# A change to a kernel

A Trainium2 kernel in raw Bass. Each change is traced through the code before it is run; then its result is given, and at the end why.

## The inputs

From the reference program:

~~~python
kernel_name = 'mk_lm_tower_d1_tok_ids2048_r4_e46c6d'
~~~

The reference program's inputs, by name, type and shape:

~~~text
x: int32 [16, 256]
L0_tok_emb_table: float32 [128, 512]
L0_tok_norm_weight: float32 [512]
L0_tok_proj_weight: float32 [512, 512]
L0_attn_Wq: float32 [512, 512]
L0_attn_Wk: float32 [512, 512]
L0_attn_Wv: float32 [512, 512]
L0_attn_Wo: float32 [512, 512]
L0_attn_gamma: float32 [32]
L0_attn_beta: float32 [32]
L0_ffn_SU_ug: float32 [512]
L0_ffn_SU_dp: float32 [2048]
L0_ffn_Wscale_ug: float32 [4096]
L0_ffn_Wscale_dp: float32 [512]
L0_ffn_W_up: float32 [2048, 512]
L0_ffn_W_gate: float32 [2048, 512]
L0_ffn_W_down: float32 [512, 2048]
~~~

## The kernel

This version passes the check below. Parts that the changes do not touch are left out, as marked.

~~~python
from contextlib import ExitStack
import concourse.bass as bass
from concourse import mybir
ALU = mybir.AluOpType
ACT = mybir.ActivationFunctionType
AX = mybir.AxisListType
F32 = mybir.dt.float32
F16 = mybir.dt.float16
I32 = mybir.dt.int32
U32 = mybir.dt.uint32
P = 128
SLOTS = 32
W_TOP = 2.0 ** 12
V_TOP = 2.0 ** 10
A_TOP = 2.0 ** 10
# ... lines 16 to 33 stand in the diff
WO_AT = (18, 20, 22, 24)
X_LOW_AT = (20, 22, 24, 26)
X_MIX_AT = (23, 25, 27, 29)
# ... lines 37 to 49 stand in the diff
    return down_splits(s - 1)[i:i + 1]
def first(n):
    return isinstance(n, int) and n == 0
def tower(nc, x, emb, norm_w, proj_w, wq, wk, wv, wo, gamma, beta, su_ug, su_dp, wsc_ug, wsc_dp,
          w_up, w_gate, w_down, c_square, c_half, c_column, out):
    VOCAB, D = emb.shape
    BATCH, SEQ = x.shape
    DH = gamma.shape[0]
    H = D // DH
    INTER = w_up.shape[0]
    DC = D // P
    FT = INTER // P
    T = 512
    NB = BATCH * SEQ // T
    QUADS = H // 4
    GROUPS = 2 * INTER // 512
    UNITS = GROUPS * DC
# ... lines 67 to 77 left out
    with ctx:
        def sb(name, shape, dt=F32):
            return ctx.enter_context(nc.sbuf_tensor(name, shape, dt))
        def sem(name):
            return ctx.enter_context(nc.semaphore(name))
        h_table = nc.dram_tensor("h_table", [VOCAB, D], F32, kind="Internal").ap()
        wgu = sb("wgu", [P, GROUPS, 4, 2, DC, P], F16)
# ... lines 85 to 87 left out
        wo_t = sb("wo_t", [P, 2, DC, D], F16)
        c16 = sb("c16", [P, 640], F16)
        ident16, cum0, cum1 = c16[:, 0:128], c16[:, 128:384], c16[:, 384:512]
        iota_row = c16[:, 512:640]
        hada16 = sb("hada16", [P, P], F16)
# ... lines 93 to 98 left out
        oT = sb("oT", [P, QUADS, 2, T], F16)
        prod = sb("prod", [P, 2, T])
        x_mid = prod[:, 0, :]
        xn16 = prod[:, 1, :].bitcast(F16)
# ... lines 103 to 111 left out
        x16 = sg[:, :].bitcast(F16).rearrange("p (l d) -> p l d", l=2)
# ... lines 113 to 119 left out
        ve = sb("ve", [P, 4])
        rstd = sb("rstd", [P, 4])
# ... lines 122 to 126 left out
        vn = sb("vn", [P, 16])
# ... lines 128 to 132 left out
        HID = [words(hid[:, i // 2, 8 * (i % 2):8 * (i % 2) + 8, :].rearrange("p a b -> p (a b)")) for i in range(4)]
        GU = [words(wgu[:, n, :, :, :, :].rearrange("p a b c d -> p (a b c d)")) for n in range(GROUPS)]
        WD = [words(wd[:, i, :, :, :, :].rearrange("p q a b c -> p (q a b c)")) for i in range(DC)]
        OT, XT = [words(t[:, :, :, :].rearrange("p a b c -> p (a b c)")) for t in (oT, xT)]
        P16 = words(p16[:, :, :, :].rearrange("p a b c -> p (a b c)"))
        H1A, late = [h1[:, i, :, :].rearrange("p a b -> p (a b)") for i in range(2)]
        small_raw = [v.rearrange("p (a b) -> p a b", a=4) for v in (XT, P16, H1A, HID[2], HID[3])]
# ... lines 140 to 145 left out
        raw = [v.rearrange("p (i d) -> p i d", i=4) for v in GU]
        gb, stat = cnt[:, 0:64], cnt[:, 64:192]
# ... lines 148 to 153 stand in the diff
        eb, eb2, ssd, st4, red, ssw = [late[:, 1920 + 16 * i:1936 + 16 * i] for i in range(6)]
        banks = [ctx.enter_context(nc.psum_tensor(f"bank{i}", [P, 512], F32)) for i in range(8)]
        GATE, UP = banks[0:2], banks[2:4]
        Y = banks[0:4]
        PICK = banks[4:6]
        COUNT = banks[7]
        HEADS = [banks[6 + i][:, 0:8 * (DH + 1)].rearrange("p (i d) -> p i d", d=DH + 1) for i in range(2)]
        WOUT = banks[6:8]
# ... lines 162 to 168 stand in the diff
        ids_land idc_land hrow_land stored
        dve_step pool_step
        emb_ss emb_n t_ready t_copied vt_ready vt_copied proj_ready tok_ready x1_ready qk_ready v_ready
# ... lines 172 to 178 stand in the diff
        heads_ready den_done rden_done o_done oh_done ol_done o_flipped oT_done
        wo_ready h1_done bn_done mv_done ve_done rstd_done xs_done xa_done xm_done xh_done xl_done
        flip_ready xc_done xhada_ready xThi_done xT_done
        gate_ready up_ready silu_done a_done ah_done al_done y_ready y_done y_last_done""".split()
        S = {n: sem(n) for n in names}
        def column(n):
            return 4 * (n // 2) + FT * (n % 2)
        def unit_place(u):
            return 2 * (u // 8) + u % 2, u // 2 % 4
        def unit_raw(x):
            if x < UNITS:
                n, i = unit_place(x)
                return raw[n][:, i, :]
            v = x - UNITS
            return WD[DOWN_ORDER[v // 4]][:, 512 * (v % 4):512 * (v % 4) + 512]
        def unit_scale(x):
            if x < UNITS:
                n, i = unit_place(x)
                return rn[:, column(n) + i:column(n) + i + 1]
            dt = DOWN_ORDER[(x - UNITS) // 4]
            return wsd_s[:, dt:dt + 1]
        def unit_home(x):
            if x < UNITS:
                n, i = unit_place(x)
# ... lines 203 to 210 stand in the diff
            return v[:, :].rearrange("p (w c) -> p w c", w=2)[:, :, 4 * g:4 * g + 4]
# ... lines 212 to 214 left out
        def _(sp):
# ... lines 216 to 245 left out
            def load_ids_rows(n):
                sp.wait_ge(S["c_land"], 16)
                sp.wait_ge(S["onehotT_ready"], n)
                nc.sync.dma_start(ids_b[:, :], x_rows[n:n + 1, :].broadcast_to([P, T])).then_inc(S["ids_land"], 16)
            def load_ids_columns(n):
                sp.wait_ge(S["c_land"], 16)
# ... lines 252 to 265 stand in the diff
                sp.wait_ge(S["ol_done"], QUADS * n + q + 1)
                nc.sync.dma_start_transpose(oT[:, q, :, :].rearrange("p l (m t) -> p (l m) t", t=P),
                                            o16.rearrange("p l d -> p (l d)")).then_inc(S["oT_land"], 16)
            def x_turn(n, m):
                sp.wait_ge(S["xl_done"], 4 * n + m + 1)
                sp.wait_ge(S["xhada_ready"], 4 * n + m)
                nc.sync.dma_start_transpose(xn16.rearrange("p (k t) -> p k t", t=P),
                                            x16.rearrange("p l d -> p (l d)")).then_inc(S["xn_land"], 16)
            def block_io(b):
# ... lines 275 to 279 left out
                for m in range(4):
# ... lines 281 to 285 left out
                    if m < 3:
                        sp.wait_ge(S["y_done"], 3 * b + m + 1)
                    else:
                        sp.wait_ge(S["y_last_done"], b + 1)
                    nc.sync.dma_start(out_rows[b, m, :, :], o_out[m][:, :]).then_inc(S["stored"], 16)
                    if b + 1 < NB and m < 3:
# ... lines 292 to 300 stand in the diff
                if s in SUMS_AT:
                    o_turn(1, SUMS_AT.index(s))
            for b in range(NB):
                block_io(b)
            sp.wait_ge(S["stored"], 16 * 4 * NB)
            sp.wait_ge(S["h_stored"], 16)
        @block.gpsimd
        def _(pool):
# ... lines 309 to 314 left out
            def power(dst, src):
                return nc.gpsimd.tensor_tensor(dst, src, mhalf[:, 0:src.shape[1]], ALU.pow)
            def pair_power(g):
                pool.wait_ge(S["gu_rn"], g + 1)
                nc.gpsimd.tensor_tensor(pair_columns(rn, g), pair_columns(ss, g),
                                        mhalf[:, 0:8].rearrange("p (w c) -> p w c", w=2), ALU.pow).then_inc(S["gu_pow"], 1)
            def bound_power(i):
                pool.wait_ge(S["bound_low"], i + 1)
                power(red[:, 8 + i:9 + i], red[:, 4 + i:5 + i]).then_inc(S["bound_pow"], 1)
# ... lines 324 to 340 left out
            first_rows()
# ... lines 342 to 353 stand in the diff
                    pool.wait_ge(S["ph_done"], H * n + h + 1)
                    pair_of_head = p_pair(n, h)
                    nc.gpsimd.tensor_tensor(pair_of_head[:, 1, h % 4, :], prod[:, h % 2, :], pair_of_head[:, 0, h % 4, :],
# ... lines 357 to 363 stand in the diff
                    nc.gpsimd.tensor_tensor(o16[:, 1, :], wide[:, :], o16[:, 0, :], ALU.subtract)\
                        .then_inc(S["ol_done"], 1)
                if s in ROWS_AT and not first(n):
# ... lines 367 to 373 left out
                if s in wo_at:
                    m = wo_at.index(s)
                    pool.wait_ge(S["ve_done"], 4 * n + m + 1)
                    power(rstd[:, m:m + 1], ve[:, m:m + 1]).then_inc(S["rstd_done"], 1)
            def feed(b, s):
                if s < FT:
# ... lines 380 to 400 stand in the diff
                feed(b, s)
                if s == 0:
# ... lines 403 to 410 stand in the diff
                product(1, s)
# ... lines 412 to 422 left out
        def _(dve):
# ... lines 424 to 435 left out
            def pair_norm(g):
                dve.wait_ge(S["gu_ss"], 8 * g + 8)
                nc.vector.tensor_scalar(pair_columns(ss, g), pair_columns(ss, g), TINY, None, ALU.max).then_inc(S["gu_rn"], 1)
            def pair_scale(g):
                dve.wait_ge(S["gu_pow"], g + 1)
                link(power_of_two(pair_columns(rnp, g), pair_columns(rn, g)))
# ... lines 442 to 451 stand in the diff
                    dve.wait_ge(S["d_ss"], k + 4)
# ... lines 453 to 464 left out
            def bound_low(i):
                dve.wait_ge(S["bound_sum"], i + 1)
                nc.vector.tensor_scalar(red[:, 4 + i:5 + i], SUMS[:, i:i + 1], TINY, None, ALU.max)\
                    .then_inc(S["bound_low"], 1)
# ... lines 469 to 481 left out
            def half_scale(i):
                dve.wait_ge(S["bound_pow"], i + 1)
                c, cu = slice(8 * i, 8 * i + 8), slice(FT + 8 * i, FT + 8 * i + 8)
                link(power_of_two(gl[:, 6 + i:7 + i], red[:, 8 + i:9 + i]))
                link(nc.vector.tensor_scalar(kap[:, c], sc[:, cu], gl[:, 6 + i:7 + i], 2.0 ** 15, ALU.mult, ALU.mult))
                link(nc.vector.tensor_tensor(kap[:, c], kap[:, c], su_d[:, c], ALU.mult))
# ... lines 488 to 518 left out
            nc.vector.tensor_copy(hada16[:, :], hada).then_inc(S["hada16_ready"], 1)
# ... lines 520 to 588 left out
            def wo_terms():
                dve.wait_ge(S["wo_sq"], 4)
                nc.vector.reduce_sum(st4[:, 4:5], st4[:, 0:4], AX.X)
                link(nc.vector.reduce_max(st4[:, 6:7], vn[:, 8:12], AX.X))
                nc.vector.tensor_tensor(st4[:, 5:6], st4[:, 6:7], st4[:, 6:7], ALU.mult).then_inc(S["wo_scale"], 1)
            def wo_total():
                dve.wait_ge(S["wo_sum"], 1)
                link(nc.vector.tensor_scalar(red[:, 0:1], SUMS[:, 0:1], TINY, None, ALU.max))
                nc.vector.tensor_tensor(red[:, 2:3], SUMS[:, 1:2], red[:, 0:1], ALU.mult).then_inc(S["wo_scale"], 1)
            def wo_fit():
                dve.wait_ge(S["wo_scale"], 3)
                link(power_of_two(gl[:, 2:3], red[:, 3:4]))
                link(nc.vector.tensor_scalar(vn[:, 0:4], vn[:, 8:12], gl[:, 2:3], 2.0 ** 15, ALU.mult, ALU.mult))
                link(nc.vector.reciprocal(gl[:, 4:5], gl[:, 2:3]))
# ... lines 603 to 609 stand in the diff
                    i = H * n + s
# ... lines 611 to 617 left out
            def head_rows(n, q):
                i = QUADS * n + q
                dve.wait_ge(S["heads_ready"], i + 1)
                for k in range(2):
                    z = HEADS[k][:, :, DH:DH + 1].rearrange("p (m h) a -> p m (h a)", m=2)
                    last = nc.vector.tensor_tensor(zr[:, 2 * k:2 * k + 2, :], z,
# ... lines 624 to 636 left out
            def x_low(n, m):
                dve.wait_ge(S["xh_done"], 4 * n + m + 1)
                nc.vector.scalar_tensor_tensor(x16[:, 1, :], wide[:, :], rstd[:, m:m + 1], x16[:, 0, :],
                                               ALU.mult, ALU.subtract).then_inc(S["xl_done"], 1)
            def xT_low(n, m):
                dve.wait_ge(S["xThi_done"], 4 * n + m + 1)
                c = slice(m * P, (m + 1) * P)
                nc.vector.tensor_tensor(xT[:, 1, :, c], PICK[1][:, :].rearrange("p (k t) -> p k t", t=P), xT[:, 0, :, c],
                                        ALU.subtract).then_inc(S["xT_done"], 1)
# ... lines 646 to 664 left out
                nc.vector.tensor_scalar(ve[:, m:m + 1], mv[:, 1:2], 1e-5, None, ALU.add).then_inc(S["ve_done"], 1)
# ... lines 666 to 673 left out
            def attend(n, s):
# ... lines 675 to 680 left out
                if s in WO_AT:
                    row_sum(n, WO_AT.index(s))
                    row_norm(n, WO_AT.index(s))
# ... lines 684 to 701 stand in the diff
                    dve.wait_ge(S["silu_done"], i + 1)
# ... lines 703 to 707 left out
            def finish(b, m):
# ... lines 709 to 712 left out
                nc.vector.scalar_tensor_tensor(o_out[m][:, :], Y[m][:, :], k_d,
                                               h1[:, bass.ds(b % 2, 1), m, :].rearrange("p a d -> p (a d)"),
# ... lines 715 to 747 stand in the diff
                else:
# ... lines 749 to 795 left out
        def _(act):
            squares = {}
            def square_sum(dst, src, name, unused=sg[:, :], **kw):
                if squares:
                    act.wait_ge(S[squares["last"]], squares[squares["last"]])
                squares[name] = squares.get(name, 0) + 1
                squares["last"] = name
                out = unused if len(src.shape) == 2 else unused.rearrange("p (k d) -> p k d", d=src.shape[2])
                nc.scalar.activation(out, src, ACT.Square, accum_out=dst, **kw).then_inc(S[name], 1)
            def copy(dst, src, **kw):
                return nc.scalar.activation(dst, src, ACT.Copy, **kw)
            def gu_square(n, i):
                if i == 0:
                    act.wait_ge(S[f"gu_land{n}"], 16)
                if n == 4 and i == 0:
                    act.wait_ge(S["v_ready"], 1)
                square_sum(ss[:, column(n) + i:column(n) + i + 1], raw[n][:, i, :], "gu_ss",
                           unused=sg[:, :] if n < 4 else HID[1][:, 0:512])
            def down_square(j, i):
                dt = DOWN_ORDER[j]
                if i == 0:
# ... lines 817 to 837 stand in the diff
                             (su_b[:, :], rows(su_ug, D))):
# ... lines 839 to 859 left out
            for n in range(2):
                for i in range(4):
                    gu_square(n, i)
            def qk_copy(i):
                act.wait_ge(S["qk_turned"], i + 1)
# ... lines 865 to 873 stand in the diff
            copy(cnt[:, :], COUNT0[:, :]).then_inc(S["count_copied"], 1)
# ... lines 875 to 878 left out
            for j in range(4):
                nc.scalar.activation(sq[:, j, :], SCORE[j][:, :], ACT.Square).then_inc(S["a_sq"], 1)
                act.wait_ge(S["a_sq"], j + 1)
                copy(att_v[:, 0, j, :, :], sq[:, j, :].rearrange("p (q v) -> p q v", v=P), scale=32.0).then_inc(S["a_hi"], 1)
            def val_high():
                act.wait_ge(S["v_ready"], 1)
                copy(val[:, 0, :, 0:DH], QKV[2][:, :].rearrange("p (h d) -> p h d", d=DH), scale=V_TOP).then_inc(S["v_hi"], 1)
            def wo_high(k):
# ... lines 887 to 893 stand in the diff
                    act.wait_ge(S["p_done"], H * n)
                    copy(cnt[:, :], COUNT[:, :]).then_inc(S["count_copied"], 1)
# ... lines 896 to 908 left out
            def xT_high(n, m):
                act.wait_ge(S["xhada_ready"], 4 * n + m + 1)
                if m == 0:
                    act.wait_ge(S["up_ready"], FT * n)
                copy(xT[:, 0, :, m * P:(m + 1) * P], PICK[1][:, :].rearrange("p (k t) -> p k t", t=P))\
                    .then_inc(S["xThi_done"], 1)
            def x_high(n, m):
                act.wait_ge(S["xm_done"], 4 * n + m + 1)
                act.wait_ge(S["rstd_done"], 4 * n + m + 1)
                if first(n):
                    act.wait_ge(S["flip_ready"], m)
                elif not (isinstance(n, int) and m == 0):
                    act.wait_ge(S["xn_land"], 16 * (4 * (n - 1) + m))
                copy(x16[:, 0, :], wide[:, :], scale=rstd[:, m:m + 1]).then_inc(S["xh_done"], 1)
# ... lines 923 to 929 left out
            def attend_first(s):
                if s in O_AT0:
                    head_high(0, O_AT0.index(s))
                if s in O_FLIP_AT0:
                    q = O_FLIP_AT0.index(s)
# ... lines 935 to 948 stand in the diff
                    act.wait_ge(S["bound_done"], 1)
                half = v % 4 // 2
                copy(wd[:, DOWN_ORDER[v // 4], v % 4, 0, :, :].rearrange("p f d -> p (f d)"), D_HADA[v % 2][:, :],
                     scale=s_w[:, half:half + 1]).then_inc(S["d_hi"], 1)
            def feed(b, s, bank, between=()):
                if s < FT:
                    i = FT * b + s
                    act.wait_ge(S["gate_ready"], i + 1)
                    nc.scalar.activation(sg[:, :], bank[:, :], ACT.Silu, scale=sc[:, s:s + 1]).then_inc(S["silu_done"], 1)
            def feed_high(b, s):
# ... lines 959 to 977 stand in the diff
                    act.wait_ge(S["sc_ready"], 2)
                feed(0, s, GATE0[s] if s < FT else None)
                for x in units_beside(s):
# ... lines 981 to 986 left out
                for v in down_splits(s):
                    unit_high(UNITS + v)
                product(1, s)
# ... lines 990 to 998 stand in the diff
                for s in range(SLOTS):
# ... lines 1000 to 1012 left out
        def _(pe):
            mm = nc.tensor.matmul
            def turn(bank, pieces, rights, done):
                for i in range(4):
                    if rights is None:
                        last = nc.tensor.transpose(bank[:, i * P:(i + 1) * P], pieces(i), ident)
                    else:
                        last = mm(bank[:, i * P:(i + 1) * P], pieces(i), rights(i), start=True, stop=True)
                last.then_inc(done, 1)
            def split_mm(dst, w, v, first, final):
# ... lines 1023 to 1028 stand in the diff
            def down_hada(v):
                if v > 1:
                    pe.wait_ge(S["d_lo"], v - 1)
                if v == 0:
                    pe.wait_ge(S["bound_low"], 3)
                pe.wait_ge(*landed(UNITS + v))
                w = wd[:, DOWN_ORDER[v // 4], v % 4, :, :, :].rearrange("p l f d -> p l (f d)")
                mm(D_HADA[v % 2][:, :], hada16[:, :], w[:, 0, :], start=True, stop=False)
                mm(D_HADA[v % 2][:, :], hada16[:, :], w[:, 1, :], start=False, stop=True).then_inc(S["d_hada"], 1)
            pe.wait_ge(S["c_land"], 16)
            def small_unit(u):
                if 4 <= u < 12:
                    pe.wait_ge(S["t_copied"], u - 3)
                if 12 <= u < 16:
# ... lines 1043 to 1052 stand in the diff
                turn(TURN_SMALL[u], lambda i: w[:, i, k * P:(k + 1) * P], r, S["t_ready"])
            pe.wait_ge(S["emb_n"], 1)
            turn(VT, lambda i: embn[:, i * P:(i + 1) * P], None, S["vt_ready"])
# ... lines 1056 to 1113 left out
            def attend(n, s):
# ... lines 1115 to 1118 left out
                for h in (0, 1) if s == 0 else (s + 1,) if s + 1 < H else ():
# ... lines 1120 to 1124 left out
                    if h < 2 and not first(n):
                        pe.wait_ge(S["xT_done"], 4 * n)
                    if not (isinstance(n, int) and i < 2):
# ... lines 1128 to 1134 stand in the diff
                    if first(n):
                        pe.wait_ge(S["oT_done"], q)
                    if not (first(n) and q == 0):
                        pe.wait_ge(S["o_done"], QUADS * n + q)
# ... lines 1139 to 1144 left out
                    for m in range(4):
                        for j in range(4):
                            for w, p in ((0, 0), (1, 0), (0, 1)):
                                begin = m % 2 == 0 and j == 0 and w == 0 and p == 0
                                final = m % 2 == 1 and j == 3 and p == 1
                                last = mm(HEADS[m // 2][:, 4 * (m % 2) + j, :], weights[:, p, j, m * P:(m + 1) * P],
                                          val[:, w, 4 * q + j, :], start=begin, stop=final, skip_group_check=True)
                    last.then_inc(S["heads_ready"], 1)
                if first(n) and s in O_FLIP_AT0:
                    q = O_FLIP_AT0.index(s)
                    pe.wait_ge(S["ol_done"], QUADS * n + q + 1)
                    bank = banks[6][:, :].bitcast(F16)
                    for l in range(2):
                        for m in range(4):
# ... lines 1159 to 1199 stand in the diff
                    last = split_mm(bank[:, :], [wgu[:, n, i, l, k, :] for l in range(2)],
                                    [xT[:, l, k, :] for l in range(2)], k == 0, k == DC - 1)
                last.then_inc(done, 1)
# ... lines 1203 to 1217 left out
            def feed(b, s):
                if s < FT:
# ... lines 1220 to 1226 left out
                    feed_half(s, 0, GATE[s % 2], S["gate_ready"])
# ... lines 1228 to 1243 stand in the diff
                        pe.wait_ge(S["xT_done"], 4)
                        pe.wait_ge(S["wo_lo"], 4)
                    if s >= 2:
                        pe.wait_ge(S["silu_done"], s - 1 if s < 9 else s)
                    pe.wait_ge(*landed(2 * s))
# ... lines 1249 to 1257 left out
                    pe.wait_ge(*landed(2 * s + 1))
                    feed_half(s, 1, UP0, S["up_ready"])
                    for v in down_third(s, 1):
                        down_hada(v)
# ... lines 1262 to 1267 stand in the diff
                attend(1, s)
                for v in down_third(s, 2):
# ... lines 1270 to 1286 left out
    ident = np.eye(P, dtype=np.float32)
# ... lines 1288 to 1310 left out
~~~

## The check

Each version is built for the chip and then run in the instruction-level simulator with its race detector on. The run must end, and the outputs must be finite and agree with the reference within bounds. A version can fail by a data race, a semaphore race, a deadlock, NaN or inf, wrong values, a read of memory that it has not written, or a refusal by the build. The simulator fills memory that was never written with NaN and refuses most reads of bytes that still belong to an earlier tile. The race detector takes semaphore waits and drains, with what follows from them, as order. Queue order serves between TensorE's matmuls and transposes, except in the row-tile case below; on another engine it does not order a compute instruction's write after an earlier compute instruction's read, whatever the distance. It also counts as data races, when nothing orders them, two engines on one PSUM bank and 32-partition quadrant, reads included; two matmuls from different row tiles of one tiling mode into one bank and quadrant; and two Pool instructions in which different Q7 cores both read or both write the same 16 partitions, the cores being counted from each operand's start partition. A wait on an engine's compute instruction covers its earlier compute instructions. Most reads of SBUF or PSUM bytes last written under another tensor's name are refused, padding included.

## Change 1, to the kernel above

~~~diff
--- before.py
+++ after.py
@@ -16,18 +16,16 @@
 TINY = 1e-30
 EXPONENT = 0x7F800000
 RING = 3
-UNIT_AT = tuple(range(2, 10)) + tuple(range(16, 24))
-UNITS_BESIDE = 8
-SQUARES_AT = {4 + j: (2 + j // 4, j % 4) for j in range(8)} | {12 + j: (4 + j // 4, j % 4) for j in range(8)} \
-    | {20 + j: (6 + j // 4, j % 4) for j in range(8)}
-NORM_AT = {13: 1, 21: 2, 29: 3}
-SCALE_AT = {15: 1, 23: 2, 31: 3}
-BOUND_AT = 17
+TURNED = 12
+UNIT_AT = tuple(range(1, 13))
+UNITS_BESIDE = 10
+SQUARES_AT = {j: (3, j) for j in range(4)} | {8 + j: (4 + j // 4, j % 4) for j in range(8)}
+WO_SQUARES_AT = (4, 5, 6, 7)
+WO_UNIT_AT = (13, 14, 15, 16)
+DOWN_SQUARES = (3, 3, 3, 3, 2, 2)
 BOUND_BESIDE, FIT_BESIDE = 1, 6
-WO_UNIT_AT = (8, 9, 10, 11)
-WO_FIT_AT = 5
-MIX_BESIDE = (0, 0, 1, 1, 2, 2, 3, 3, 4, 4, 5, 5, 6, 6, 7, 7)
-SPLIT_BESIDE = (9, 9, 9, 10, 10, 10, 11, 11, 11, 12, 12, 12, 13, 13, 13, 14)
+MIX_BESIDE = (2, 2, 3, 3, 4, 4, 5, 5, 6, 6, 7, 7, 8, 8, 9, 9)
+SPLIT_BESIDE = (10, 10, 10, 11, 11, 11, 12, 12, 12, 13, 13, 13, 14, 14, 14, 15)
 DOWN_ORDER = (3, 2, 0, 1)
 SUMS_AT = (4, 8, 12, 15)
 ROWS_AT = (17, 19, 21, 23)
@@ -37,13 +35,14 @@
 HEADS_AT0 = (4, 8, 12, 16)
 O_AT0 = (5, 9, 13, 16)
 O_FLIP_AT0 = (6, 10, 14, 17)
-WO_AT0 = (18, 19, 20, 21)
-X_HIGH_AT0 = (19, 20, 22, 23)
-X_FLIP_AT0 = (21, 22, 23, 24)
+SLOTS0 = 18
 def units_before(s):
     return [UNIT_AT.index(s)] if s in UNIT_AT else []
 def units_beside(s):
-    return [len(UNIT_AT) + 2 * s, len(UNIT_AT) + 2 * s + 1] if s < UNITS_BESIDE else []
+    return [TURNED + 2 * s, TURNED + 2 * s + 1] if s < UNITS_BESIDE else []
+def down_squares(s):
+    first = sum(DOWN_SQUARES[:s])
+    return range(first, first + DOWN_SQUARES[s]) if s < len(DOWN_SQUARES) else ()
 def down_splits(s):
     return [v for v in range(16) if SPLIT_BESIDE[v] == s]
 def down_third(s, i):
@@ -148,6 +147,7 @@
         prm = wide[0:52, 0:128]
         stage = [late[:, 512 * i:512 * i + 512].bitcast(F16).rearrange("p (l d) -> p l d", l=2) for i in range(RING)]
         v_diag = late[:, 1024:1536].rearrange("p (a b) -> p a b", a=4)
+        unit_diag = [late[:, 128 * i:128 * i + 128] for i in range(4)]
         p16_odd = hid[:, 0, 0:8, :].rearrange("p (l j) t -> p l j t", l=2)
         ident, hada = late[:, 1536:1664], late[:, 1664:1792]
         ss, rn, rnp, inv = [late[:, 1792 + 32 * i:1824 + 32 * i] for i in range(4)]
@@ -162,7 +162,8 @@
         GATE0, UP0, D_HADA = [banks[0], banks[1]] * 4 + [banks[0]] * 8, banks[2], [banks[3], banks[1]]
         COUNT0 = banks[2]
         SUMS = banks[3]
-        TURN_SMALL = [banks[4], banks[5], banks[0], banks[1]] * 3 + [banks[0], banks[3]] * 2 + [banks[0], banks[1]] * 2
+        TURN_SMALL = [banks[4], banks[5], banks[0], banks[1]] * 3 + [banks[0], banks[3]] * 2
+        TURN = banks[0:3]
         VT, PROJ, QKV, QK_TURN, SCORE = banks[6], banks[7], [banks[7], banks[6], banks[1]], banks[4:6], banks[4:8]
         names = """c_land e_land nw_land p_land w_land0 w_land1 w_land2 w_land3 par_land h_stored
         gu_land0 gu_land1 gu_land2 gu_land3 gu_land4 gu_land5 gu_land6 gu_land7 d_land0 d_land1 d_land2 d_land3
@@ -172,7 +173,7 @@
         prm_ready prm_copied hada16_ready
         feat_ready score_ready a_sq a_hi a_lo v_hi v_lo wo_hi wo_lo wo_scale wo_sum
         wv_sq wv_ss wv_diag wo_sq pow_asked pow_given qk_turned qk_copied
-        gu_ss gu_rn gu_pow gu_scaled st_scaled st_hi st_lo st_low turn_land0 turn_land1 turn_land2
+        gu_ss gu_rn gu_pow gu_scaled turned st_diag st_scaled st_hi st_lo st_low turn_land0 turn_land1 turn_land2
         d_ss d_mix sc_ready bound_asked bound_sum bound_low bound_pow bound_done
         d_hada d_hi d_lo oT_land xn_land
         onehotT_ready onehot_ready count_ready count_copied picked p_done ph_done pl_done
@@ -203,8 +204,14 @@
                 return wgu[:, n, i, :, :, :].rearrange("p l k f -> p (l k) f")
             v = x - UNITS
             return wd[:, DOWN_ORDER[v // 4], v % 4, :, :, :].rearrange("p l f d -> p (l f) d")
+        def turning(x):
+            return S[f"turn_land{(x - TURNED) % RING}"]
         def landed(x):
-            return S[f"turn_land{x % RING}"], 16 * (x // RING + 1)
+            if x < TURNED:
+                return S["st_lo"], x + 1
+            return turning(x), 16 * ((x - TURNED) // RING + 1)
+        def stage_of(x):
+            return stage[(x - TURNED) % RING]
         def p_pair(n, h):
             return p16_odd if first(n) and h // 4 % 2 else p16
         def pair_columns(v, g):
@@ -252,14 +259,12 @@
                 sp.wait_ge(S["hrow_land"], 64 * n)
                 nc.sync.dma_start(ids_c[:, :], x_cols[n, :, :]).then_inc(S["idc_land"], 16)
             def unit_turn(x):
-                if x < 8:
-                    sp.wait_ge(S["st_lo"], x + 1)
-                elif x < UNITS:
-                    sp.wait_ge(S["st_low"], x - 7)
+                if x < UNITS:
+                    sp.wait_ge(S["st_low"], x - TURNED + 1)
                 else:
-                    sp.wait_ge(S["st_lo"], x - UNITS + 9)
-                nc.sync.dma_start_transpose(unit_home(x), stage[x % RING].rearrange("p l d -> p (l d)"))\
-                    .then_inc(landed(x)[0], 16)
+                    sp.wait_ge(S["st_lo"], x - UNITS + TURNED + 1)
+                nc.sync.dma_start_transpose(unit_home(x), stage_of(x).rearrange("p l d -> p (l d)"))\
+                    .then_inc(turning(x), 16)
             def o_turn(n, q):
                 if q == 0:
                     sp.wait_ge(S["wo_ready"], 4 * n)
@@ -292,9 +297,6 @@
                         x_turn(b + 1, m + 1)
             load_ids_rows(1)
             load_ids_columns(1)
-            for s in range(SLOTS):
-                for x in units_before(s):
-                    unit_turn(x)
             for s in range(SUMS_AT[3] + 1):
                 for x in units_beside(s) + [UNITS + v for v in down_splits(s)]:
                     unit_turn(x)
@@ -342,12 +344,9 @@
             def wo_power():
                 pool.wait_ge(S["wo_scale"], 2)
                 power(red[:, 3:4], red[:, 2:3]).then_inc(S["wo_scale"], 1)
-            def unit_scaled(x):
-                pool.wait_ge(S["gu_scaled"], x // 8 + 1)
-                nc.gpsimd.tensor_scalar(unit_raw(x), unit_raw(x), unit_scale(x), None, ALU.mult).then_inc(S["st_scaled"], 1)
             def unit_low(x):
                 pool.wait_ge(S["st_hi"], x + 1)
-                nc.gpsimd.tensor_tensor(stage[x % RING][:, 1, :], unit_raw(x), stage[x % RING][:, 0, :], ALU.subtract)\
+                nc.gpsimd.tensor_tensor(stage_of(x)[:, 1, :], unit_raw(x), stage_of(x)[:, 0, :], ALU.subtract)\
                     .then_inc(S["st_low"], 1)
             def product(n, h):
                 if h < H:
@@ -357,7 +356,7 @@
                                             ALU.subtract)\
                         .then_inc(S["pl_done"], 1)
             def attend(n, s):
-                sums_at, wo_at = (O_AT0, WO_AT0) if first(n) else (SUMS_AT, WO_AT)
+                sums_at, wo_at = (O_AT0, ()) if first(n) else (SUMS_AT, WO_AT)
                 if s in sums_at:
                     q = sums_at.index(s)
                     pool.wait_ge(S["oh_done"], QUADS * n + q + 1)
@@ -380,21 +379,23 @@
                     pool.wait_ge(S["ah_done"], FT * b + s + 1)
                     nc.gpsimd.tensor_tensor(hid[:, 1, s, :], a32[:, :], hid[:, 0, s, :], ALU.subtract)\
                         .then_inc(S["al_done"], 1)
-            for s in range(SLOTS):
-                for x in units_before(s + 2):
-                    if x >= 8:
-                        unit_scaled(x)
+            def row_power(m):
+                pool.wait_ge(S["ve_done"], m + 1)
+                power(rstd[:, m:m + 1], ve[:, m:m + 1]).then_inc(S["rstd_done"], 1)
+            for s in range(SLOTS0):
                 product(0, s)
                 attend(0, s)
-                if s == WO_FIT_AT - 2:
+                if s == 6:
+                    pair_power(1)
+                if s == 10:
                     wo_power()
-                for x in units_before(s):
-                    if x >= 8:
-                        unit_low(x)
-                if s in NORM_AT:
-                    pair_power(NORM_AT[s])
-                if s == BOUND_AT + 2:
-                    bound_power(0)
+            row_power(0)
+            pair_power(2)
+            row_power(1)
+            bound_power(0)
+            row_power(2)
+            row_power(3)
+            pair_power(3)
             def pair(b, s):
                 if s:
                     product(b + 1, s)
@@ -403,8 +404,6 @@
                     product(b + 1, s)
                 attend(b + 1, s)
             for s in range(SLOTS):
-                for x in units_beside(s):
-                    unit_scaled(x)
                 feed(0, s)
                 for x in units_beside(s):
                     unit_low(x)
@@ -442,10 +441,22 @@
                 nc.vector.reciprocal(pair_columns(inv, g), pair_columns(rnp, g))
                 nc.vector.tensor_scalar(pair_columns(rn, g), pair_columns(rnp, g), W_TOP, None, ALU.mult)\
                     .then_inc(S["gu_scaled"], 1)
+            def unit_diagonal(x):
+                n, i = unit_place(x)
+                if x >= 4:
+                    dve.wait_ge(S["turned"], x - 3)
+                dve.wait_ge(S["gu_scaled"], x // 8 + 1)
+                nc.vector.tensor_scalar(unit_diag[x % 4], ident, unit_scale(x), None, ALU.mult).then_inc(S["st_diag"], 1)
             def unit_low(x):
                 dve.wait_ge(S["st_hi"], x + 1)
-                nc.vector.scalar_tensor_tensor(stage[x % RING][:, 1, :], unit_raw(x), unit_scale(x), stage[x % RING][:, 0, :],
-                                               ALU.mult, ALU.subtract).then_inc(S["st_lo"], 1)
+                if x < TURNED:
+                    n, i = unit_place(x)
+                    nc.vector.tensor_tensor(wgu[:, n, i, 1, :, :].rearrange("p k f -> p (k f)"), TURN[x % 3][:, :],
+                                            wgu[:, n, i, 0, :, :].rearrange("p k f -> p (k f)"), ALU.subtract)\
+                        .then_inc(S["st_lo"], 1)
+                else:
+                    nc.vector.scalar_tensor_tensor(stage_of(x)[:, 1, :], unit_raw(x), unit_scale(x), stage_of(x)[:, 0, :],
+                                                   ALU.mult, ALU.subtract).then_inc(S["st_lo"], 1)
             def down_mix(k):
                 dt = DOWN_ORDER[k // 4]
                 if k % 4 == 0:
@@ -603,7 +614,7 @@
                 nc.vector.tensor_scalar(k_o, gl[:, 4:5], 2.0 ** -15 / V_TOP, None, ALU.mult).then_inc(S["wo_scale"], 1)
             def wo_low(k):
                 dve.wait_ge(S["wo_hi"], k + 1)
-                nc.vector.scalar_tensor_tensor(wo_t[:, 1, k, :], TURN_SMALL[16 + k][:, :], vn[:, k:k + 1], wo_t[:, 0, k, :],
+                nc.vector.scalar_tensor_tensor(wo_t[:, 1, k, :], TURN[(TURNED + k) % 3][:, :], vn[:, k:k + 1], wo_t[:, 0, k, :],
                                                ALU.mult, ALU.subtract).then_inc(S["wo_lo"], 1)
             def product(n, s):
                 if s < H:
@@ -684,18 +695,28 @@
             def attend_first(s):
                 if s in O_AT0:
                     head_rows(0, O_AT0.index(s))
-                if s in WO_AT0:
-                    m = WO_AT0.index(s)
+            def tail():
+                for m in range(4):
                     row_sum(0, m)
                     if m:
                         x_low(0, m - 1)
                     if m > 1:
                         xT_low(0, m - 2)
                     row_norm(0, m)
-                if s == WO_AT0[3] + 1:
-                    xT_low(0, 2)
-                    x_low(0, 3)
-                    xT_low(0, 3)
+                    if m == 0:
+                        pair_norm(2)
+                        half_terms(0)
+                    if m == 1:
+                        pair_scale(2)
+                        bound_low(0)
+                    if m == 2:
+                        half_scale(0)
+                    if m == 3:
+                        pair_norm(3)
+                xT_low(0, 2)
+                x_low(0, 3)
+                xT_low(0, 3)
+                pair_scale(3)
             def feed(b, s, bank):
                 if s < FT:
                     i = FT * b + s
@@ -715,33 +736,30 @@
                                                ALU.mult, ALU.add).then_inc(S["y_done" if m < 3 else "y_last_done"], 1)
             att_low(0)
             att_low(1)
-            for s in range(SLOTS):
+            for s in range(SLOTS0):
                 product(0, s)
                 if s < 2:
                     att_low(2 + s)
-                if s == 1:
-                    wo_terms()
                 if s == 2:
                     val_low()
-                    wo_total()
-                for x in units_before(s):
-                    if x < 8:
-                        unit_low(x)
-                if s == WO_FIT_AT:
-                    wo_fit()
+                for x in units_before(s - 1):
+                    unit_low(x)
                 if s - 1 in WO_UNIT_AT:
                     wo_low(WO_UNIT_AT.index(s - 1))
+                for x in units_before(s + 1):
+                    unit_diagonal(x)
                 attend_first(s)
-                if s in NORM_AT:
-                    pair_norm(NORM_AT[s])
-                if s in SCALE_AT:
-                    pair_scale(SCALE_AT[s])
-                if s == BOUND_AT:
-                    half_terms(0)
-                if s == BOUND_AT + 2:
-                    bound_low(0)
-                if s == BOUND_AT + 4:
-                    half_scale(0)
+                if s == 5:
+                    pair_norm(1)
+                if s == 7:
+                    pair_scale(1)
+                if s == 8:
+                    wo_terms()
+                if s == 9:
+                    wo_total()
+                if s == 11:
+                    wo_fit()
+            tail()
             for s in range(SLOTS):
                 if s == 0:
                     ids(1)
@@ -817,21 +835,24 @@
                     act.wait_ge(S[f"d_land{dt}"], 16)
                 square_sum(ssd[:, 4 * dt + i:4 * dt + i + 1], WD[dt][:, 512 * i:512 * i + 512], "d_ss", unused=HID[1][:, 0:512])
             def unit_high(x):
-                if x < 8:
-                    act.wait_ge(S["gu_scaled"], 1)
-                elif x < UNITS:
-                    act.wait_ge(S["st_scaled"], x - 7)
+                if x < TURNED:
+                    n, i = unit_place(x)
+                    act.wait_ge(S["turned"], x + 1)
+                    copy(wgu[:, n, i, 0, :, :].rearrange("p k f -> p (k f)"), TURN[x % 3][:, :]).then_inc(S["st_hi"], 1)
+                    return
+                if x >= TURNED + RING:
+                    act.wait_ge(*landed(x - RING))
+                else:
+                    act.wait_ge(S["wo_ready"], 1)
+                if x < UNITS:
+                    act.wait_ge(S["gu_scaled"], x // 8 + 1)
+                    copy(unit_raw(x), unit_raw(x), scale=unit_scale(x)).then_inc(S["st_scaled"], 1)
+                    act.wait_ge(S["st_scaled"], x - TURNED + 1)
+                    copy(stage_of(x)[:, 0, :], unit_raw(x)).then_inc(S["st_hi"], 1)
                 else:
                     act.wait_ge(S["d_mix"], 4 * ((x - UNITS) // 4) + 4)
                     act.wait_ge(S["bound_done"], 1)
-                if x == 2:
-                    act.wait_ge(S["t_ready"], 16)
-                if x >= RING:
-                    act.wait_ge(*landed(x - RING))
-                if 8 <= x < UNITS:
-                    copy(stage[x % RING][:, 0, :], unit_raw(x)).then_inc(S["st_hi"], 1)
-                else:
-                    copy(stage[x % RING][:, 0, :], unit_raw(x), scale=unit_scale(x)).then_inc(S["st_hi"], 1)
+                    copy(stage_of(x)[:, 0, :], unit_raw(x), scale=unit_scale(x)).then_inc(S["st_hi"], 1)
             for dst, src in ((c16[:, :], c_half), (ccol[:, :], c_column), (gb[:, 0:DH], rows(gamma, DH)),
                              (gb[:, DH:2 * DH], rows(beta, DH)), (prm[0:16, :], in_rows(su_dp)),
                              (prm[16:48, :], in_rows(wsc_ug)), (prm[48:52, :], in_rows(wsc_dp)),
@@ -865,9 +886,8 @@
                 copy(qkT[:, 512 * i:512 * i + 512], QK_TURN[i][:, :]).then_inc(S["qk_copied"], 1)
             for u in range(12, 16):
                 small_copy(u)
-            act.wait_ge(S["w_land3"], 16)
-            for rt in range(DC):
-                square_sum(st4[:, rt:rt + 1], small_raw[4][:, rt, :], "wo_sq")
+            for i in range(4):
+                gu_square(2, i)
             qk_copy(0)
             act.wait_ge(S["feat_ready"], 2)
             act.wait_ge(S["count_ready"], 1)
@@ -887,7 +907,7 @@
                 if k == 0:
                     act.wait_ge(S["wo_scale"], 4)
                 act.wait_ge(S["t_ready"], 17 + k)
-                copy(wo_t[:, 0, k, :], TURN_SMALL[16 + k][:, :], scale=vn[:, k:k + 1]).then_inc(S["wo_hi"], 1)
+                copy(wo_t[:, 0, k, :], TURN[(TURNED + k) % 3][:, :], scale=vn[:, k:k + 1]).then_inc(S["wo_hi"], 1)
             def product(n, s):
                 if s == 0 and not first(n):
                     act.wait_ge(S["count_ready"], n + 1)
@@ -935,14 +955,21 @@
                     act.wait_ge(S["o_flipped"], q + 1)
                     copy(oT[:, q, :, :], banks[6][:, :].bitcast(F16).rearrange("p (l t) -> p l t", l=2))\
                         .then_inc(S["oT_done"], 1)
-                if s in X_HIGH_AT0:
-                    x_high(0, X_HIGH_AT0.index(s))
-                if s in X_FLIP_AT0:
-                    m = X_FLIP_AT0.index(s)
-                    act.wait_ge(S["flip_ready"], m + 1)
-                    act.wait_ge(S["xhada_ready"], m)
-                    copy(xn16, PICK[0][:, :].bitcast(F16)).then_inc(S["xc_done"], 1)
-                    xT_high(0, m)
+            def x_copied(m):
+                act.wait_ge(S["flip_ready"], m + 1)
+                act.wait_ge(S["xhada_ready"], m)
+                copy(xn16, PICK[0][:, :].bitcast(F16)).then_inc(S["xc_done"], 1)
+            def tail():
+                for m in range(4):
+                    if m:
+                        x_copied(m - 1)
+                    x_high(0, m)
+                    if m:
+                        xT_high(0, m - 1)
+                    gu_square(6 + m // 2, 2 * (m % 2))
+                    gu_square(6 + m // 2, 2 * (m % 2) + 1)
+                x_copied(3)
+                xT_high(0, 3)
             def down_unit(v):
                 act.wait_ge(S["d_hada"], v + 1)
                 if v == 0:
@@ -959,19 +986,22 @@
                 if s < FT:
                     act.wait_ge(S["a_done"], FT * b + s + 1)
                     copy(hid[:, 0, s, :], a32[:, :]).then_inc(S["ah_done"], 1)
-            for s in range(SLOTS):
+            for s in range(SLOTS0):
                 product(0, s)
                 if s == 1:
                     val_high()
                 for x in units_before(s):
                     unit_high(x)
-                if s - 1 in WO_UNIT_AT:
-                    wo_high(WO_UNIT_AT.index(s - 1))
+                if s in WO_UNIT_AT:
+                    wo_high(WO_UNIT_AT.index(s))
                 attend_first(s)
                 if s in SQUARES_AT:
                     gu_square(*SQUARES_AT[s])
-                if s >= 28:
-                    down_square((s - 28) // 4, s % 4)
+                if s in WO_SQUARES_AT:
+                    act.wait_ge(S["w_land3"], 16)
+                    rt = WO_SQUARES_AT.index(s)
+                    square_sum(st4[:, rt:rt + 1], small_raw[4][:, rt, :], "wo_sq")
+            tail()
             act.wait_ge(S["sc_ready"], 1)
             for s in range(SLOTS):
                 if s == 8:
@@ -990,9 +1020,8 @@
                 attend(1, s)
                 for v in down_third(s, 2):
                     down_unit(v)
-                if s < 6:
-                    down_square(1 + s // 2, 2 * (s % 2))
-                    down_square(1 + s // 2, 2 * (s % 2) + 1)
+                for i in down_squares(s):
+                    down_square(i // 4, i % 4)
             act.wait_ge(S["y_ready"], 4)
             act.wait_ge(S["stored"], 64)
             with act.Fori(1, NB - 1) as b:
@@ -1023,6 +1052,21 @@
                 mm(dst, w[0], v[0], start=first, stop=False)
                 mm(dst, w[0], v[1], start=False, stop=False)
                 return mm(dst, w[1], v[0], start=False, stop=final)
+            def ring_wait(y):
+                if y == 1:
+                    pe.wait_ge(S["v_lo"], 2)
+                if 3 <= y < TURNED + 3:
+                    pe.wait_ge(S["st_lo"], y - 2)
+                if y >= TURNED + 3:
+                    pe.wait_ge(S["wo_lo"], y - TURNED - 2)
+            def unit_turn(x):
+                n, i = unit_place(x)
+                ring_wait(x)
+                pe.wait_ge(S["st_diag"], x + 1)
+                turn(TURN[x % 3], lambda k: raw[n][:, i, k * P:(k + 1) * P], lambda k: unit_diag[x % 4], S["turned"])
+            def wo_turn(k):
+                ring_wait(TURNED + k)
+                turn(TURN[(TURNED + k) % 3], lambda i: small_raw[4][:, i, k * P:(k + 1) * P], None, S["t_ready"])
             def bound_sum(i):
                 pe.wait_ge(S["bound_asked"], i + 1)
                 mm(SUMS[:, i:i + 1], ones, st4[:, 8 + i:9 + i], start=True, stop=True).then_inc(S["bound_sum"], 1)
@@ -1043,10 +1087,6 @@
                     pe.wait_ge(S["t_copied"], max(12, u - 1))
                 if u == 13:
                     pe.wait_ge(S["prm_copied"], 1)
-                if u == 17:
-                    pe.wait_ge(S["v_lo"], 2)
-                if u >= 18:
-                    pe.wait_ge(S["wo_lo"], u - 17)
                 w = small_raw[u // 4]
                 k = u % 4
                 r = (lambda i: v_diag[:, i, :]) if u // 4 == 3 else None
@@ -1128,7 +1168,7 @@
                         pe.wait_ge(S["p_done"], i - 1)
                     mm(PICK[h % 2][:, :], att[:, 0, h, :], onehotT[:, :], start=True, stop=False)
                     mm(PICK[h % 2][:, :], att[:, 1, h, :], onehotT[:, :], start=False, stop=True).then_inc(S["picked"], 1)
-                heads_at, wo_at, mix_at = (HEADS_AT0, WO_AT0, X_FLIP_AT0) if first(n) else (SUMS_AT, WO_AT, X_MIX_AT)
+                heads_at, wo_at, mix_at = (HEADS_AT0, (), ()) if first(n) else (SUMS_AT, WO_AT, X_MIX_AT)
                 if s in heads_at:
                     q = heads_at.index(s)
                     pe.wait_ge(S["pl_done"], H * n + 4 * q + 4)
@@ -1159,41 +1199,53 @@
                             c = (4 * l + m) * P
                             last = nc.tensor.transpose(bank[:, c:c + P], o16[:, l, m * P:(m + 1) * P], ident16)
                     last.then_inc(S["o_flipped"], 1)
-                if first(n) and s in X_FLIP_AT0:
-                    m = X_FLIP_AT0.index(s)
-                    pe.wait_ge(S["xl_done"], 4 * n + m + 1)
-                    pe.wait_ge(S["xc_done"], 4 * n + m)
-                    bank = PICK[0][:, :].bitcast(F16)
-                    for i in range(2):
-                        for k in range(DC):
-                            c = (DC * i + k) * P
-                            last = nc.tensor.transpose(bank[:, c:c + P], x16[:, i, k * P:(k + 1) * P], ident16)
-                    last.then_inc(S["flip_ready"], 1)
                 if s in mix_at:
-                    m = mix_at.index(s)
-                    if first(n):
-                        pe.wait_ge(S["xc_done"], m + 1)
-                    else:
-                        pe.wait_ge(S["xn_land"], 16 * (4 * (n - 1) + m + 1))
-                    pe.wait_ge(S["xT_done"], 4 * n + m)
-                    if first(n) and m == 0:
-                        pe.wait_ge(S["hada16_ready"], 1)
-                    mm(PICK[1][:, :], hada16[:, :], xn16[:, 0:512], start=True, stop=False)
-                    mm(PICK[1][:, :], hada16[:, :], xn16[:, 512:1024], start=False, stop=True).then_inc(S["xhada_ready"], 1)
+                    x_mix(n, mix_at.index(s))
                 if s in wo_at:
-                    m = wo_at.index(s)
-                    if m == 0 and first(n):
-                        pe.wait_ge(S["oT_done"], QUADS)
-                        pe.wait_ge(S["wo_lo"], 4)
-                    elif m == 0:
-                        pe.wait_ge(S["oT_land"], 16 * QUADS * n)
-                    if m >= 2:
-                        pe.wait_ge(S["h1_done"], 4 * n + m - 1)
-                    c = slice(m * P, m * P + P)
+                    wo_rows(n, wo_at.index(s))
+            def x_flip(m):
+                pe.wait_ge(S["xl_done"], m + 1)
+                pe.wait_ge(S["xc_done"], m)
+                bank = PICK[0][:, :].bitcast(F16)
+                for i in range(2):
                     for k in range(DC):
-                        last = split_mm(WOUT[m % 2][:, :], [oT[:, k, i, c] for i in range(2)],
-                                        [wo_t[:, i, k, :] for i in range(2)], k == 0, k == DC - 1)
-                    last.then_inc(S["wo_ready"], 1)
+                        c = (DC * i + k) * P
+                        last = nc.tensor.transpose(bank[:, c:c + P], x16[:, i, k * P:(k + 1) * P], ident16)
+                last.then_inc(S["flip_ready"], 1)
+            def x_mix(n, m):
+                if first(n):
+                    pe.wait_ge(S["xc_done"], m + 1)
+                else:
+                    pe.wait_ge(S["xn_land"], 16 * (4 * (n - 1) + m + 1))
+                pe.wait_ge(S["xT_done"], 4 * n + m)
+                if first(n) and m == 0:
+                    pe.wait_ge(S["hada16_ready"], 1)
+                mm(PICK[1][:, :], hada16[:, :], xn16[:, 0:512], start=True, stop=False)
+                mm(PICK[1][:, :], hada16[:, :], xn16[:, 512:1024], start=False, stop=True).then_inc(S["xhada_ready"], 1)
+            def wo_rows(n, m):
+                if m == 0 and first(n):
+                    pe.wait_ge(S["oT_done"], QUADS)
+                    pe.wait_ge(S["wo_lo"], 4)
+                elif m == 0:
+                    pe.wait_ge(S["oT_land"], 16 * QUADS * n)
+                if m >= 2:
+                    pe.wait_ge(S["h1_done"], 4 * n + m - 1)
+                c = slice(m * P, m * P + P)
+                for k in range(DC):
+                    last = split_mm(WOUT[m % 2][:, :], [oT[:, k, i, c] for i in range(2)],
+                                    [wo_t[:, i, k, :] for i in range(2)], k == 0, k == DC - 1)
+                last.then_inc(S["wo_ready"], 1)
+            def tail():
+                wo_rows(0, 0)
+                wo_rows(0, 1)
+                wo_rows(0, 2)
+                x_flip(0)
+                wo_rows(0, 3)
+                bound_sum(0)
+                for m in range(4):
+                    x_mix(0, m)
+                    if m < 3:
+                        x_flip(m + 1)
             def feed_half(s, half, bank, done):
                 n, i = 2 * (s // 4) + half, s % 4
                 for k in range(DC):
@@ -1228,16 +1280,17 @@
                     feed_half(s, 1, UP[s % 2], S["up_ready"])
                 else:
                     feed_down(b, s)
-            for s in range(SLOTS):
+            for s in range(SLOTS0):
                 attend(0, s)
                 if s == 0:
                     value()
-                if s == 1:
+                if s == 9:
                     wo_sum()
+                for x in units_before(s):
+                    unit_turn(x)
                 if s in WO_UNIT_AT:
-                    small_unit(16 + WO_UNIT_AT.index(s))
-                if s == BOUND_AT + 1:
-                    bound_sum(0)
+                    wo_turn(WO_UNIT_AT.index(s))
+            tail()
             for s in range(SLOTS):
                 if s < FT:
                     if s == 0:
@@ -1262,6 +1315,8 @@
                 else:
                     if s == FT:
                         pe.wait_ge(S["silu_done"], FT)
+                    for v in down_third(s, 0) + down_third(s, 1):
+                        down_hada(v)
                     if s < FT + 4:
                         pe.wait_ge(S["d_lo"], 13 + s - FT)
                     feed_down(0, s)
~~~

### Trace

1. Hunks in order.
- Constants: units 0..11 become "turned" (UNIT_AT 1..12), 20 units stand beside block 0 (slots 0..9). MIX, SPLIT and the down squares shift.
- Views: `unit_diag` at late[0:512], `TURN = banks[0:3]`, TURN_SMALL cut to 16, semaphores `turned` and `st_diag`.
- `landed`, `turning`, `stage_of` use TURNED. SP drops the early transposes.
- Pool: `unit_scaled` goes, `row_power` and a straight tail come.
- DVE: `unit_diagonal`, a two-way `unit_low`, `tail`, the pair norms moved.
- ACT: `unit_high` in three forms, squares reordered, `tail`.
- PE: `ring_wait`, `unit_turn`, `wo_turn`, `x_flip`/`x_mix`/`wo_rows`, `tail`, and `down_hada` in the s >= FT branch.

2. Arithmetic of the turn. `mm(bank, raw[n][:, i, k*128..], unit_diag)` gives out[c, r] = raw[r, c] * scale[r], laid out (k f), which is the order of `wgu[:, n, i, l, k, f]`. The matmul computes lhsT.T @ rhs. Four start=True matmuls share a bank, each start clearing written bits over the whole bank, but nothing accumulates, so the PSUM page's rule does no harm. 512 fp32 columns fill one bank. `unit_low` takes one PSUM and one SBUF input, which is legal.

3. Does the in-place overwrite lose raw data? raw[n][:, i, :] is 2048 bytes, and so is wgu[:, n, i]. ACT writes the high half after `turned >= x+1`, when all four matmuls have read. DVE writes the low half after st_hi x+1. ACT's own earlier square read is ordered by gu_ss -> gu_rn -> gu_pow -> gu_scaled -> st_diag -> turned. No early overwrite.

4. Ring of three banks. Unit x: DVE diagonal at slot x, PE and ACT at slot x+1, DVE low at slot x+2.
- x=0: bank 0; the earlier small turns there feed `value()`, issued before it.
- x=1: bank 1 held QKV[2]; `v_lo >= 2` comes from `val_low` at DVE slot 2, before anything there that needs turn 1.
- x=2: bank 2 held COUNT0; ACT copied it before the attention highs that the picks descend from. The pick waits are partly unseen.
- x=3: st_lo 1, freeing bank 0. x=11: st_lo 9, unit 8, bank 2.
- wo_turn(0), y=12: st_lo 10, unit 9, bank 0. y=14: st_lo 12. y=15: wo_lo 1, bank 0.
Each wait names the last reader of its bank.

5. `unit_diag` ring of four: x=4 waits turned 1, which read slot 0. It does not touch v_diag at 1024. Could late[0:512] hold earlier data at slot 0? The setup views and users are partly left out, and nothing printed places anything there. The later stage writes (x=12..14) wait `wo_ready >= 1`, after all turns in PE order.

6. Scales. gu_ss reaches 8 in the prelude, 12 with gu_square(2,·), 16 after slot 3. `pair_norm(1)` at DVE slot 5, power at Pool slot 6, scale at DVE slot 7, diagonal of unit 8 at slot 8 wanting gu_scaled 2. In time. Slots 8..15 bring 24, the tail 32. Whether SP's load behind gu_land2 waits on anything ACT does later is in left-out lines.

7. Wo path. ACT squares at slots 4..7, wo_terms at 8, PE wo_sum and DVE wo_total at 9, Pool power at 10, fit at 11, wo_high(0) at 13 waiting wo_scale 4. `wo_turn` has no w_land3 wait of its own: is its read of HID[3] ordered? PE's wo_sum consumes wo_terms' result, which waits wo_sq 4, behind ACT's `w_land3`. The body of wo_sum is unseen but it must read st4. t_ready continues at 17..20, as wo_high expects.

8. Tail, run by hand for a cycle.
- PE: wo_rows 0, 1; row 2 needs h1_done 1; x_flip(0) needs xl_done 1; row 3 needs h1_done 2; bound_sum(0) needs bound_asked 1.
- DVE m=0: row sum, norm, pair_norm(2) (gu_ss 24, met), half_terms. m=1: row sum, x_low(0) needs xh_done 1 from ACT and rstd_done 1 from Pool; then pair_scale(2) and bound_low(0), which wants PE's bound_sum, whose needs are already given.
- Pool: after pair_power(2) and row_power(1), bound_power(0) feeds half_scale at m=2.
- DVE m=2: xT_low(0) wants xThi_done 1, from x_mix(0) after x_flip(0).
- m=3: x_low(2) wants xh_done 3 from ACT m=2, wanting flip_ready 2, from x_flip(1) on xl_done 2. ACT m=3 wants rstd_done 4, from `row_norm(0,3)`, issued before `pair_norm(3)`. The squares then bring gu_ss to 32 and pair_norm(3) passes; Pool's last instruction serves pair_scale(3).
No cycle.

9. Tail memory. x_high(m) rewrites x16 after flip_ready m; xn16 is rewritten after xhada_ready m; bank 4 after xc_done m, bank 5 after xT_done m. Bank 6 for wo_rows(0,0) follows oT_done 4. Squares n=6, 7 dump into HID[1], not into sg where x16 lives. This is clean.

10. Beside units. x=12: ACT scales in place, waits st_scaled 1, then writes the high half; Pool waits st_hi 13; SP waits st_low 1. x=15 waits landed(12) = turn_land0 >= 16. x=31: st_low 20, turn_land1 16*7. v=0 is x=32: st_lo 13; v=15: st_lo 28 = 12 + 16. ACT's in-place write of raw follows gu_scaled x//8+1, which covers the square. PE slot 6 wants landed(12), made at slot 0.

11. Down squares give 3, 6, 9, 12, 14, 16. Mix k=0 at slot 2 wants d_ss 4, k=12 at slot 8 wants 16. The split at slot 10 wants d_mix 4, slot 14 wants 16, given at slot 9.

12. Split 15 now sits at slot 15, so `down_third(16, 0)` = [15]. PE would have skipped it at s >= FT, but the new loop issues it with d_lo >= 14. Its bank 1 is Y[1]. The wait `13 + s - FT` over four slots fits Y[0] using chunks 12..15 at slots 16..19, and d_lo 16 is then met before Y[1]. feed_down's body is left out. ACT and DVE must serve thirds 0 and 1 at slot 16 too; those lines are left out. SP's range ends at 15 and includes it.

13. Does block 1's h1 half overwrite a live stage? Row 0 goes to late[0:512] at slot 18. The last transpose from stage 0 is x=45, covered through landed -> d_hada -> d_hi -> d_lo on DVE's own waits. x=47 is in stage 2, covered before row 2 at slot 22.

14. Banks at block 0: `wo_lo >= 4` covers banks 0, 1 and 2 after the turns; bank 3 holds SUMS until bound_low 3. Removed names (WO_AT0, X_HIGH_AT0, BOUND_AT) have no printed use left.

15. Weighing: no printed line yields a fault. The riskiest new access is the turn's in-place replacement of raw weights, closed by `act.wait_ge(S["turned"], x + 1)`. Residual risk lies in unseen users of late[0:512], the gu_land2 load order, and slot 16 on ACT and DVE. The forecast is a pass.

Verdict before the run: it passes the check (chance of passing: 82 in 100).

### Result

The version passed the check. It also gave the right result on a Trainium2 chip.

## Why change 1 passed

A near version deadlocked:

~~~text
DeadlockException: Deadlock detected!
simulate(): machine quiescent with 8 timeline(s) still parked — deadlock:
  The program has branches, so an instruction said to be still to come may never run.
  Core 0: ACT is stuck at I-2907 (Activation, kernel.py:824): d_hada (Sem182) is 15 and must be >= 16. Everything found on this core that adds to it has run; PE I-4666 (Matmult, kernel.py:1081) is the last in program order.
  Core 0: PE is stuck at I-4726 (EventSemaphore, just before kernel.py:1052): d_lo (Sem184) is 15 and must be >= 16. DVE I-1647 (TensorScalarPtr, kernel.py:474) would add 1, but DVE is stuck at it.
[cut]
~~~

From that version to this one:

~~~diff
--- before.py
+++ after.py
@@ -1316,4 +1316,6 @@
                     if s == FT:
                         pe.wait_ge(S["silu_done"], FT)
+                    for v in down_third(s, 0) + down_third(s, 1):
+                        down_hada(v)
                     if s < FT + 4:
                         pe.wait_ge(S["d_lo"], 13 + s - FT)
~~~

The easiest break is the last split. `SPLIT_BESIDE` now ends in 15, so `down_splits(15)` is [15] and `down_third(16, 0)` is [15]: split 15 falls in slot 16, which is FT, the branch that had no first or second third. The added `for v in down_third(s, 0) + down_third(s, 1): down_hada(v)` issues it there.

The near version lacks only those two lines. Splits 0 to 14 raise `d_hada` to 15. ACT's `act.wait_ge(S["d_hada"], v + 1)` with v = 15 needs 16, and the message says every found incrementer has run. DVE's low half follows ACT, so `d_lo` stays 15, and PE stops at `13 + s - FT` = 16, in slot 19.

With the lines, `down_hada(15)` waits for `d_lo` 14, already supplied by earlier splits, and comes before slot 16's `feed_down`. The bank it fills, `banks[1]`, is also Y[1]; the waits of 13 to 16 over slots 16 to 19 appear to let the first output tile start while split 15 drains, though the body of `feed_down` is not printed. Before the change the last split was at slot 14, so its third fell in slot 15, below FT.

The deciding rule is the code's own: every awaited increment must be issued before its waiter can block the issuer. This version passed the simulator and separately gave the right result on the chip.

The trace in hindsight. The forecast was right. Step 12 decided it: it placed split 15 in slot 16, noted that PE "would have skipped it at s >= FT" without the new loop, and counted `d_lo` up to 16. Steps 4, 5, 6, 7 and 12 rest partly on left-out lines: pick waits, users of `late[0:512]`, the gu_land2 load order, the body of `wo_sum`, ACT and DVE thirds at slot 16, and `feed_down`. The pass settles that none of these breaks the simulated run; the near message also shows ACT waiting for `d_hada` 16, so ACT does serve split 15.

To carry over. When a slot table is shifted so that work crosses a phase boundary (here s = FT), check on each engine that the branch beyond the boundary still issues the last item, and count its semaphore to the final awaited value.
